# A change to a kernel

A Trainium2 kernel in raw Bass. Each change is traced through the code before it is run; then its result is given, and at the end why.

## The inputs

From the reference program:

~~~python
kernel_name = 'mk_macaron_d1_jaxref_r8_3975e0'
_drawn_inputs = setup_inputs
def setup_inputs(seed: int=0):
    np.random.seed(seed)
    _w = jnp.asarray
    def _L0_attn_setup():
        import jax, jax.numpy as jnp
        import numpy as np
        HEADS = 16
        KV_HEADS = 4
        DIM_HEAD = 128
        DIM = 256
        ROPE_BASE = 10000.0
        def rotate_half(t):
            t1, t2 = jnp.split(t, 2, axis=-1)
            return jnp.concatenate((-t2, t1), axis=-1)
        def apply_rotary(t, cos, sin):
            return t * cos + rotate_half(t) * sin
        key = jax.random.key(seed)
        ks = jax.random.split(key, 6)
        b, n = (4, 128)
        s = 1.0 / np.sqrt(DIM)
        x = jax.random.normal(ks[0], (b, n, DIM), dtype=jnp.float32)
        Wq = jax.random.normal(ks[1], (DIM, HEADS * DIM_HEAD), dtype=jnp.float32) * s
        Wk = jax.random.normal(ks[2], (DIM, KV_HEADS * DIM_HEAD), dtype=jnp.float32) * s
        Wv = jax.random.normal(ks[3], (DIM, KV_HEADS * DIM_HEAD), dtype=jnp.float32) * s
        Wo = jax.random.normal(ks[4], (HEADS * DIM_HEAD, DIM), dtype=jnp.float32) * s
        head_scale = 1.0 + 0.02 * jax.random.normal(ks[5], (1, HEADS, 1, 1), dtype=jnp.float32)
        return {'x': x, 'Wq': Wq, 'Wk': Wk, 'Wv': Wv, 'Wo': Wo, 'head_scale': head_scale}
    _L0_attn_in = _L0_attn_setup()
    def _L0_ffn_setup():
        import jax, jax.numpy as jnp
        import numpy as np
        D_MODEL = 256
        D_EXPERT = 1024
        EPS = 1e-08
        def ternary_quant(w):
            scale = jnp.mean(jnp.abs(w)) + EPS
            q = jnp.clip(jnp.round(w / scale), -1.0, 1.0) * scale
            return w + jax.lax.stop_gradient(q - w)
        key = jax.random.key(seed)
        k_x, k_up, k_gate, k_down = jax.random.split(key, 4)
        std_in = 1.0 / np.sqrt(D_MODEL)
        std_exp = 1.0 / np.sqrt(D_EXPERT)
        return {'x': jax.random.normal(k_x, (4, 256, D_MODEL), dtype=jnp.float32), 'W_up': jax.random.normal(k_up, (D_EXPERT, D_MODEL), dtype=jnp.float32) * std_in, 'W_gate': jax.random.normal(k_gate, (D_EXPERT, D_MODEL), dtype=jnp.float32) * std_in, 'W_down': jax.random.normal(k_down, (D_MODEL, D_EXPERT), dtype=jnp.float32) * std_exp}
    _L0_ffn_in = _L0_ffn_setup()
    _d = {'L0_attn_x': _L0_attn_in['x'], 'L0_attn_Wq': _L0_attn_in['Wq'], 'L0_attn_Wk': _L0_attn_in['Wk'], 'L0_attn_Wv': _L0_attn_in['Wv'], 'L0_attn_Wo': _L0_attn_in['Wo'], 'L0_attn_head_scale': _L0_attn_in['head_scale'], 'L0_ffn_W_up': _L0_ffn_in['W_up'], 'L0_ffn_W_gate': _L0_ffn_in['W_gate'], 'L0_ffn_W_down': _L0_ffn_in['W_down']}
    _x0 = _d['L0_attn_x']
    _d['L0_attn_x'] = jax.random.normal(jax.random.fold_in(jax.random.key(seed), 1), (16, 256, 256), dtype=_x0.dtype)
    del _x0
    return _d
def setup_inputs(seed=0):
    import zlib
    import numpy as np
    out = dict(_drawn_inputs(seed))
    spreads = {}
    factors = {}
    for name, (base, spread) in spreads.items():
        noise = np.random.default_rng([zlib.crc32(name.encode()), seed]).standard_normal(out[name].shape)
        drawn = base * np.exp(spread * noise) if base else spread * noise
        out[name] = jnp.asarray(drawn.astype(out[name].dtype))
    for name, factor in factors.items():
        out[name] = (out[name] * factor).astype(out[name].dtype)
    return out
~~~

## The kernel

This version passes the check below. Parts that the changes do not touch are left out, as marked.

~~~python
from contextlib import ExitStack
import numpy as np
import concourse.bass as bass
from concourse import mybir
F32 = mybir.dt.float32
F16 = mybir.dt.float16
ALU = mybir.AluOpType
ACT = mybir.ActivationFunctionType
AX = mybir.AxisListType
BATCH, SEQ, D = 16, 256, 256
HEADS, KV, DH = 16, 4, 128
E = 1024
TOK = BATCH * SEQ
P = 128
DC = D // P
FC = E // P
TILE = 512
TILES = TOK // TILE
SUB = TILE // P
PAIRS = HEADS // 2
STEPS = BATCH * PAIRS
EPS = 1e-5
LNS = 16.0
WTOP = 1024.0
WMIN = 1e-12
QS = 2.0 ** -7
VS = 2.0 ** -8
PS = 2.0 ** 12
HSC = 2.0 ** -5
MASKED = -1e36
def program(nc, x, wq, wk, wv, wo, hscale, wu, wg, wd, cos_t, sin_t, out):
    ctx = ExitStack()
    with ctx:
        def sb(name, shape, dt):
            return ctx.enter_context(nc.sbuf_tensor(name, shape, dt))
        def pb(name):
            return ctx.enter_context(nc.psum_tensor(name, [P, 512], F32))
        def sem(name):
            return ctx.enter_context(nc.semaphore(name))
        X = sb("X", [P, TOK // P * D], F32)
        XX = sb("XX", [P, BATCH * 2 * DC * SEQ], F16)
        XXB = XX[:, :].rearrange("p (b m) -> p b m", b=BATCH)
        NHL = sb("NHL", [P, 2, 2, 512], F16)
        NHL2 = sb("NHL2", [P, 2, 512], F16)
        TU = sb("TU", [P, DC, E], F16)
        TG = sb("TG", [P, DC, E], F16)
        TD = sb("TD", [P, FC, D], F16)
        WQH, WQL = (sb(n, [P, DC, HEADS * DH], F16) for n in ("WQH", "WQL"))
        WKH, WKL = (sb(n, [P, DC, KV * DH], F16) for n in ("WKH", "WKL"))
        WVH, WVL = (sb(n, [P, DC, KV * DH], F16) for n in ("WVH", "WVL"))
        WOH, WOL = (sb(n, [P, HEADS, D], F16) for n in ("WOH", "WOL"))
        ARENA = sb("ARENA", [P, 8192], F32)
        RQ, RO = ARENA[:, 0:4096], ARENA[:, 4096:8192]
        OH = ARENA[:, 0:2048].bitcast(F16)
        OL = ARENA[:, 2048:4096].bitcast(F16)
        XN7 = ARENA[:, 4096:5120].rearrange("p (t c s d) -> p t c s d", t=2, c=DC, s=2)
        IDF = sb("IDF", [P, P], F32)
        ONES = sb("ONES", [P, P], F32)
        MASK = sb("MASK", [P, 2 * P], F32)
        SCR = sb("SCR", [P, 9216], F32)
        RU, RG, RD = X[:, 4096:6144], X[:, 6144:8192], SCR[:, 4096:6144]
        RK, RV = SCR[:, 7168:8192], SCR[:, 8192:9216]
        def pieces(lo, hi, dt, b):
            a = SCR[:, lo:hi]
            return (a.bitcast(dt) if dt is not F32 else a).rearrange("p (b n) -> p b n", b=b)
        SG, H32 = pieces(0, 1024, F32, 2), pieces(1024, 2048, F32, 2)
        HH, HL = pieces(2048, 3072, F16, 4), pieces(3072, 4096, F16, 4)
        XN = SCR[:, 6144:7168].rearrange("p (t c s d) -> p t c s d", t=2, c=DC, s=2)
        M1, M2 = pieces(0, 1024, F32, 2), pieces(1024, 2048, F32, 2)
        QF, KF = pieces(3072, 4096, F32, 2), pieces(4096, 5120, F32, 2)
        VH, VL = (ARENA[:, lo:lo + 512].bitcast(F16).rearrange("p (g n) -> p g n", g=2) for lo in (6656, 7168))
        EX = SCR[:, 5632:7168].rearrange("p (b n) -> p b n", b=2)
        PR = ARENA[:, 5120:6656].bitcast(F16).rearrange("p (b n) -> p b n", b=2)
        PT = SCR[:, 7168:8704].bitcast(F16).rearrange("p (b k n) -> p b k n", b=2, k=12)
        XN2 = SCR[:, 8704:9216].rearrange("p (c s d) -> p c s d", c=DC, s=2)
        COS = sb("COS", [P, 256], F32)
        SIN = sb("SIN", [P, 256], F32)
        ST = sb("ST", [P, 4, 6], F32)
        MV = sb("MV", [P, 4, 2], F32)
        VE = sb("VE", [P, 4], F32)
        RSTD = sb("RSTD", [P, 4], F32)
        NB = sb("NB", [P, 4], F32)
        NEGHALF = sb("NEGHALF", [P, 4], F32)
        WARM = sb("WARM", [P, 2], F32)
        HS = sb("HS", [P, HEADS], F32)
        PSUMS = sb("PSUMS", [P, 4], F32)
        FSC = sb("FSC", [P, 4], F32)
        FHALF = sb("FHALF", [P, 4], F32)
        FNEG = sb("FNEG", [P, 4], F32)
        FREC = sb("FREC", [P, 4], F32)
        SU16 = sb("SU16", [P, 1], F32)
        CS = sb("CS", [P, 1], F32)
        CY0 = sb("CY0", [P, 1], F32)
        CY = sb("CY", [P, 1], F32)
        PMAX = sb("PMAX", [P, 16], F32)
        PM4 = sb("PM4", [P, P], F32)
        AMC = sb("AMC", [P, 1], F32)
        AMD = sb("AMD", [P, 4], F32)
        AMG = sb("AMG", [P, 4], F32)
        AREC = sb("AREC", [P, 4], F32)
        AFAC = sb("AFAC", [P, 4], F32)
        SCQ0 = sb("SCQ0", [P, 1], F32)
        SCQ = sb("SCQ", [P, 1], F32)
        CW0 = sb("CW0", [P, 1], F32)
        CW = sb("CW", [P, 1], F32)
        NM = sb("NM", [P, 2, 4], F32)
        RS = sb("RS", [P, 2, 4], F32)
        RI = sb("RI", [P, 2, 4], F32)
        bank = [pb(f"bank{i}") for i in range(8)]
        UB, GB, YB, TB = bank[0:2], bank[2:4], bank[4:6], bank[6:8]
        FTOT = [YB[i % 2][:, 0:1] for i in range(3)]
        AMAX = TB[1][:, 0:4]
        PJ, SBK, OB, WB, RB = bank[0:2], bank[2:4], (bank[4], bank[6]), bank[5], bank[7]
        xin = [sem(f"x_in{i}") for i in range(4)]
        ffn_raw = [sem(f"ffn_raw{i}") for i in range(3)]
        attn_raw, hs_in, tab_in = sem("attn_raw"), sem("hs_in"), sem("tab_in")
        consts = sem("consts_ready")
        neghalf = sem("neghalf_ready")
        ones = sem("ones_ready")
        f_part = [sem(f"f_partial{i}") for i in range(3)]
        tern = [sem(f"ternary_ready{i}") for i in range(3)]
        f_tot, f_sc, less = (sem(n) for n in ("f_total", "f_scales", "tern_cmp"))
        a_sc_dve = sem("a_scale_steps")
        hs_mul, a_part, a_tot, a_sc = sem("wo_head_scaled"), sem("a_partial"), sem("a_total"), sem("a_scales")
        a_turn, a_diag = sem("a_partial_turned"), sem("a_diagonal")
        w_hi, w_ready = sem("w_hi"), sem("attn_weights_ready")
        ln_st, ln_mv, ln_ve, ln_rs, ln_nb, ln_xn, ln_hi, ln_lo = (
            sem("ln_" + n) for n in ("stats", "meanvar", "vareps", "rstd", "bias", "xn", "hi", "lo"))
        ln_x = [sem(f"ln_turned{i}") for i in range(2)]
        ln_t0, ln_xh0, ln_xl0 = (sem("ln_first_" + n) for n in ("turned", "xh", "xl"))
        ff = [{n: sem(f"{n}_{l}") for n in ("u_done", "g_done", "silu_done", "h_done", "hh_done", "hl_done",
                                            "down_done", "y_done", "x_done")} for l in range(2)]
        half_done, out_done = sem("last_sums_half_done"), sem("out_done")
        proj, swap, mul, add, v_hi, v_lo = (
            sem(n) for n in ("proj_done", "rope_swapped", "rope_mul", "rope_add", "v_hi", "v_lo"))
        s_done, mx, ex, rcp, pn = (
            sem(n) for n in ("scores_done", "max_done", "exp_done", "recip_done", "probs_normed"))
        pt_t = [sem(f"probs_turned{i}") for i in range(2)]
        p_hi, p_lo, o_done, oh, ol = (
            sem(n) for n in ("probs_hi", "probs_lo", "o_done", "o_hi", "o_lo"))
        w_done, x2, a_st, a_mv, a_ve, a_rs, a_xn, a_hi, a_lo, a_x = (
            sem("at_" + n) for n in ("wo_done", "x2", "stats", "meanvar", "vareps", "rstd", "xn", "hi", "lo", "turned"))
        xv = x.rearrange("b (t p) d -> p (b t) d", p=P)
        ov = out.rearrange("b (t p) d -> p (b t) d", p=P)
        XV = X[:, :].rearrange("p (j d) -> p j d", d=D)
        def wait(eng, s, value):
            if not isinstance(value, int) or value > 0:
                eng.wait_ge(s, value)
        def wait_alone(eng, s, value):
            if not isinstance(value, int):
                value = eng.to_reg(value)
                eng.wait_ge(consts, 5)
            eng.wait_ge(s, value)
        BLOCKS = ((0, 128), (128, 384))
        flat = lambda a: a[:, :, :].rearrange("p c n -> p (c n)")
        CUTS = [(RQ, WQH, WQL, 1024, 0), (RK, WKH, WKL, 256, 1), (RV, WVH, WVL, 256, 2), (RO, WOH, WOL, 1024, 3)]
        CUT0 = 4
        LAG = 3
        EARLY = 3
        TERNARY = {-1: [(0, 0), (1, 0)], 0: [(0, 1), (1, 1), (0, 2)], 1: [(2, 0)], 2: [(2, 1), (1, 2)], 4: [(0, 3), (1, 3)],
                   5: [(2, 2)], 7: [(2, 3)]}
        ORDER = [q for f in TERNARY for q in TERNARY[f]]
        MAXIMA = {9: [(1, 0)], 13: [(0, 1)], 15: [(0, 0)], 18: [(2, 0), (3, 0)], 20: [(0, 2)], 21: [(3, 3)], 22: [(0, 3), (3, 1)],
                  29: [(3, 2)]}
        def quarter(i, q):
            raw, t = ((RU, TU), (RG, TG), (RD, TD))[i]
            if i < 2:
                cut = lambda a: a[:, :, q * 256:(q + 1) * 256]
                return cut(raw.rearrange("p (c e) -> p c e", c=DC)), cut(t)
            return raw[:, q * 512:(q + 1) * 512], flat(t)[:, q * 512:(q + 1) * 512]
        def real(b, i, lag):
            return not isinstance(b, int) or 0 <= PAIRS * b + i - lag < STEPS
        NORMS = {}
        def norm_job(q, tile, stats, bias, center, hi, lo):
            for work, piece in (("stats", stats), ("bias", bias), ("center", center), ("hi", hi), ("lo", lo)):
                NORMS.setdefault((work, piece), []).append((q, tile))
        norm_job(1, 1, -1, 1, 2, 3, 3)
        for n in range(1, TILES):
            at = FC * n
            if n < TILES - 1:
                norm_job(2 * n, n + 1, at, at + 2, at + 3, at + 3, at + 3)
                norm_job(2 * n + 1, n - 1, at + 4, at + 6, at + 7, at + 9, at + 9)
            else:
                norm_job(2 * n, n - 1, at + 3, at + 5, at + 6, at + 6, at + 7)
        def norms(work, n, f):
            return NORMS.get((work, FC * n + f), ())
        def turned_ahead(q):
            return (q + 1) % 2, q // 2
        def ends(b):
            return None if isinstance(b, int) and not 0 <= b - 2 < BATCH else b - 2
        def x_tile(n, part, c):
            return XXB[:, bass.ds(2 * n, 2), part * 512 + c * SEQ:part * 512 + (c + 1) * SEQ]
        def x_rows(b, part, c, lo=0, size=SEQ):
            return XX[:, bass.ds(b * 1024 + (part * 512 + c * SEQ + lo), size)]
        def batches(eng, body):
            body(0)
            body(1)
            with eng.Fori(2, BATCH) as b:
                body(b)
            body(BATCH)
        def for_tiles(eng, body):
            body(0)
            with eng.Fori(1, TILES) as n:
                body(n)
        block = ctx.enter_context(nc.Block())
        @block.sync
        def _(sp):
            sp.dma_start(XV[:, 0:4, :], xv[:, 0:4, :]).then_inc(xin[0], 16)
            sp.dma_start(RU, wu.rearrange("(c p) e -> p c e", p=P)).then_inc(ffn_raw[0], 16)
            sp.dma_start(RG, wg.rearrange("(c p) e -> p c e", p=P)).then_inc(ffn_raw[1], 16)
            sp.dma_start(RD, wd.rearrange("(c p) d -> p c d", p=P)).then_inc(ffn_raw[2], 16)
            sp.dma_start(XV[:, 4:8, :], xv[:, 4:8, :]).then_inc(xin[1], 16)
            sp.dma_start(XV[:, 8:12, :], xv[:, 8:12, :]).then_inc(xin[2], 16)
            sp.dma_start(RK, wk.rearrange("(c p) e -> p c e", p=P)).then_inc(attn_raw, 16)
            sp.dma_start(RV, wv.rearrange("(c p) e -> p c e", p=P)).then_inc(attn_raw, 16)
            sp.dma_start(RQ, wq.rearrange("(c p) e -> p c e", p=P)).then_inc(attn_raw, 16)
            sp.dma_start(RO, wo.rearrange("(h p) d -> p h d", p=P)).then_inc(attn_raw, 16)
            def turn_norm(q, tile, turned):
                if isinstance(q, int):
                    sp.wait_ge(ln_lo, q)
                else:
                    ready = sp.to_reg(q)
                    sp.wait_ge(consts, 5)
                    sp.wait_ge(ln_lo, ready)
                sp.dma_start_transpose(XX[:, bass.ds(tile * 2048, 2048)].rearrange("p (k n) -> p k n", n=P),
                                       NHL[:, :, :, :].rearrange("p t m n -> p (t m n)")).then_inc(ln_x[turned], 16)
            def turn_rows(e):
                if isinstance(e, int):
                    sp.wait_ge(a_lo, e + 1)
                else:
                    ready = sp.to_reg(e + 1)
                    sp.wait_ge(consts, 5)
                    sp.wait_ge(a_lo, ready)
                sp.dma_start_transpose(XX[:, bass.ds(e * 1024, 1024)].rearrange("p (k n) -> p k n", n=P),
                                       NHL2[:, :, :].rearrange("p m n -> p (m n)")).then_inc(a_x, 16)
            turn_norm(1, 1, 1)
            sp.wait_ge(tern[0], 4)
            sp.wait_ge(tern[1], 4)
            sp.dma_start(XV[:, 12:32, :], xv[:, 12:32, :]).then_inc(xin[3], 16)
            with sp.Fori(1, TILES - 1) as n:
                turn_norm(2 * n, n + 1, 0)
                turn_norm(2 * n + 1, n - 1, 1)
            turn_norm(2 * TILES - 2, TILES - 2, 0)
            def turn_probs(par):
                sp.dma_start_transpose(PT[:, par, :, :], PR[:, par, :]).then_inc(pt_t[par], 16)
            def batch(b):
                for i in range(PAIRS):
                    if real(b, i, 3):
                        e, par = PAIRS * b + i - 3, (i - 3) % 2
                        if isinstance(e, int):
                            sp.wait_ge(p_lo, e + 1)
                            wait(sp, o_done, e - 1)
                        else:
                            ready, used = sp.to_reg(e + 1), sp.to_reg(e - 1)
                            sp.wait_ge(consts, 5)
                            sp.wait_ge(p_lo, ready)
                            sp.wait_ge(o_done, used)
                        turn_probs(par)
                    if isinstance(b, int) and (b, i) == (0, 3):
                        turn_norm(2 * TILES - 1, TILES - 1, 1)
                    if i == 2 and ends(b) is not None:
                        turn_rows(ends(b))
            batches(sp, batch)
            turn_rows(BATCH - 1)
            with sp.Fori(0, TILES - 1) as n:
                sp.wait_ge(ff[1]["x_done"], n * SUB + SUB)
                sp.dma_start(ov[:, bass.ds(n * SUB, SUB), :], XV[:, bass.ds(n * SUB, SUB), :]).then_inc(out_done, 16)
            for half in range(2):
                j = TOK // P - SUB + 2 * half
                sp.wait_ge(ff[1]["x_done"], j + 2)
                sp.dma_start(ov[:, j:j + 2, :], XV[:, j:j + 2, :]).then_inc(out_done, 16)
            sp.wait_ge(out_done, 16 * (TILES + 1))
        @block.gpsimd
        def _(gp):
            gp.memset(NEGHALF[:, :], -0.5).then_inc(neghalf, 1)
            gp.memset(PMAX[:, :], 0.0).then_inc(consts, 1)
            gp.memset(IDF[:, :], 0.0).then_inc(consts, 1)
            gp.memset(MASK[:, :], 0.0).then_inc(consts, 1)
            gp.wait_ge(consts, 3)
            gp.affine_select(out=IDF[:, :], in_=IDF[:, :], compare_op=ALU.not_equal, fill=1.0, base=0,
                             pattern=[[-1, P]], channel_multiplier=1).then_inc(consts, 1)
            gp.affine_select(out=MASK[:, P:2 * P], in_=MASK[:, P:2 * P], compare_op=ALU.is_ge, fill=MASKED, base=0,
                             pattern=[[-1, P]], channel_multiplier=1).then_inc(consts, 1)
            gp.memset(ONES[:, :], 1.0).then_inc(ones, 1)
            gp.memset(PM4[:, :], 0.0).then_inc(ones, 1)
            def rstd(q):
                wait(gp, ln_xn, 4 * q)
                wait_alone(gp, ln_mv, 4 * q + 4)
                gp.tensor_scalar(VE[:, :], MV[:, :, 1], 1.0 / LNS ** 2, EPS / LNS ** 2, ALU.mult, ALU.add).then_inc(ln_ve, 1)
                gp.wait_ge(ln_ve, q + 1)
                gp.tensor_tensor(RSTD[:, :], VE[:, :], NEGHALF[:, :], ALU.pow).then_inc(ln_rs, 1)
            def piece(layer, n, f):
                s = ff[layer]
                gp.wait_ge(s["hh_done"], FC * n + f + 1)
                gp.tensor_tensor(HL[:, f % 4, :], H32[:, f % 2, :], HH[:, f % 4, :], ALU.subtract).then_inc(s["hl_done"], 1)
                if layer == 0:
                    for q, _ in norms("stats", n, f):
                        rstd(q)
                if layer == 1 and isinstance(n, int) and (n, f) == (0, EARLY):
                    rows_rstd(BATCH - 1)
            def ffn(layer, n):
                for f in range(EARLY if layer == 1 and isinstance(n, int) and n == 0 else 0, FC):
                    piece(layer, n, f)
            def rope_add(r, m, dst, scored):
                wait(gp, s_done, scored)
                gp.wait_ge(mul, r + 1)
                gp.tensor_tensor(dst, M1[:, m, :], M2[:, m, :], ALU.add).then_inc(add, 1)
            def rows_rstd(e):
                wait_alone(gp, a_mv, 2 * e + 2)
                gp.tensor_scalar(VE[:, 0:2], MV[:, 0:2, 1], 1.0 / LNS ** 2, EPS / LNS ** 2, ALU.mult, ALU.add).then_inc(a_ve, 1)
                gp.wait_ge(a_ve, e + 1)
                gp.tensor_tensor(RSTD[:, 0:2], VE[:, 0:2], NEGHALF[:, 0:2], ALU.pow).then_inc(a_rs, 1)
            def norm(e, par):
                wait_alone(gp, rcp, e + 1)
                for hh in range(2):
                    for blk, (lo, hi) in enumerate(BLOCKS):
                        c, lo, hi = 2 * hh + blk, 384 * hh + lo, 384 * hh + hi
                        last = gp.tensor_scalar(EX[:, par, lo:hi], EX[:, par, lo:hi], RI[:, par, c:c + 1], PS, ALU.mult, ALU.mult)
                last.then_inc(pn, 1)
            def batch(b):
                for i in range(PAIRS):
# ... lines 322 to 324 left out
                    if real(b, i, 0):
                        if k == 0:
                            if isinstance(b, int) and b + i == 0:
                                gp.wait_ge(ff[0]["down_done"], FC * TILES - 2)
                            rope_add(r - 1, 1 - m, KF[:, g, :], 8 * u - 8)
                        if isinstance(b, int) and b + i == 0:
                            gp.wait_ge(ff[0]["down_done"], FC * TILES)
                        rope_add(r, m, QF[:, i % 2, :], 2 * t - 2)
                    if real(b, i, 2):
                        norm(t - 2, i % 2)
                    if i == 0 and ends(b) is not None:
                        rows_rstd(ends(b))
                    if isinstance(b, int) and b == BATCH and 3 <= i < 3 + EARLY:
# ... lines 338 to 348 left out
        def _(act):
# ... lines 350 to 352 left out
            def first_hi():
                for c in range(DC):
                    act.wait_ge(ln_t0, c + 1)
                    act.copy(x_tile(0, 0, c), TB[c][:, :].rearrange("p (t n) -> p t n", t=2)).then_inc(ln_xh0, 1)
            def norm_center(q, tile):
                act.wait_ge(ln_nb, q)
                if q == 1:
                    act.wait_ge(ln_t0, DC)
                else:
                    act.wait_ge(ln_lo, q - 1)
                for s in range(SUB):
                    act.activation(XN[:, s // 2, :, s % 2, :], X[:, tile * (SUB * D) + s * D:tile * (SUB * D) + (s + 1) * D].rearrange("p (c d) -> p c d", c=DC),
                                   ACT.Identity, bias=NB[:, s:s + 1], scale=RSTD[:, s:s + 1]).then_inc(ln_xn, 1)
            def norm_hi(q, turned, times, rows=XN):
                act.wait_ge(ln_xn, 4 * q + 4)
                wait(act, ln_x[turned], 16 * times)
                act.copy(NHL[:, :, 0, :], rows.rearrange("p t c s d -> p t (c s d)")).then_inc(ln_hi, 1)
            def high(layer, n, f):
                s = ff[layer]
                j = FC * n + f
                act.wait_ge(s["h_done"], j + 1)
                wait(act, s["down_done"], j - 3)
                act.copy(HH[:, f % 4, :], H32[:, f % 2, :]).then_inc(s["hh_done"], 1)
            def piece(layer, n, f):
                s = ff[layer]
                j = FC * n + f
                if layer == 1 and isinstance(n, int) and j == 0:
# ... lines 380 to 383 left out
                if layer == 0 and n + f == 0:
                    act.wait_ge(ffn_raw[2], 16)
                    act.activation(flat(TD), RD, ACT.Abs, accum_out=PSUMS[:, 2:3]).then_inc(f_part[2], 1)
                if f > 0:
                    high(layer, n, f - 1)
                elif not isinstance(n, int) or n > 0:
                    high(layer, n - 1, FC - 1)
                if layer == 0:
# ... lines 392 to 398 left out
            def ffn(layer, n):
                for f in range(EARLY if layer == 1 and isinstance(n, int) and n == 0 else 0, FC):
                    piece(layer, n, f)
            def weights(n, f):
                h = FC * n + f - 10
                if 0 <= h < HEADS // 2:
# ... lines 405 to 407 left out
                    for h in range(2 * h, 2 * h + 2):
                        act.mul(RO[:, h * D:(h + 1) * D], RO[:, h * D:(h + 1) * D], HS[:, h:h + 1]).then_inc(hs_mul, 1)
                for i, piece in enumerate((2, 2, 5, 6)):
                    if n >= CUT0 and f == piece:
                        act.wait_ge(a_sc, 1)
# ... lines 413 to 415 left out
            def rows_hi(e):
                act.wait_ge(a_xn, 2 * e + 2)
                wait(act, a_x, 16 * e)
                act.copy(NHL2[:, 0, :], XN2.rearrange("p c s d -> p (c s d)")).then_inc(a_hi, 1)
# ... lines 420 to 430 left out
            def rope_swap(r, m):
                wait(act, add, r - 1)
                for d, s in ((0, 64), (64, 0)):
                    last = act.copy(M2[d:d + 64, m, :], PJ[m][s:s + 64, :])
                last.then_inc(swap, 1)
            def batch(b):
                for i in range(PAIRS):
                    g, k = divmod(i, 4)
                    u, t = 2 * b + g, PAIRS * b + i
                    if real(b, i, 0):
                        r, m = 5 * u + 1 + k, (5 * g + 1 + k) % 2
                        if k == 0:
                            act.wait_ge(proj, 6 * u + 1)
                            if isinstance(b, int) and b + i == 0:
                                act.wait_ge(ff[0]["hl_done"], FC * TILES - 1)
                            rope_swap(r - 1, 1 - m)
                        act.wait_ge(proj, 6 * u + 2 + k)
                        if isinstance(b, int) and b + i == 0:
                            act.wait_ge(ff[0]["hl_done"], FC * TILES)
                        rope_swap(r, m)
                        if isinstance(b, int) and b + i == 0:
                            act.activation(WARM[:, 1:2], NEGHALF[:, 0:1], ACT.Exp)
                    if real(b, i, 2):
                        e, par = t - 2, i % 2
                        wait(act, p_lo, e - 1)
                        for hh in range(2):
                            act.wait_ge(mx, 2 * e + hh + 1)
                            for blk, (lo, hi) in enumerate(BLOCKS):
                                c = 2 * hh + blk
                                last = act.activation(EX[:, par, 384 * hh + lo:384 * hh + hi], SBK[hh][:, lo:hi], ACT.Exp, bias=NM[:, par, c:c + 1],
# ... lines 461 to 471 left out
                    if real(b, i, 5):
# ... lines 473 to 475 left out
                        act.mul(OH[:, h:h + 2 * SEQ], OB[(i - 5) % 2][:, :], 1.0 / PS).then_inc(oh, 1)
                    if i == 2 and ends(b) is not None:
                        rows_hi(ends(b))
                    if isinstance(b, int) and b == BATCH and 2 <= i < 2 + EARLY:
# ... lines 480 to 486 left out
        def _(pe):
            def first_turn():
                for s in range(SUB):
                    pe.wait_ge(ln_xn, s + 1)
                for c in range(DC):
                    for s in range(SUB):
                        last = pe.transpose(TB[c][:, s * P:(s + 1) * P], XN[:, s // 2, c, s % 2, :], IDF[:, :])
                    last.then_inc(ln_t0, 1)
            def keep_warm(times):
                for _ in range(times):
                    pe.matmul(GB[1][:, 0:P], IDF[:, :], IDF[:, :], start=True, stop=True)
            def total(i):
                if i == 0:
                    pe.wait_ge(ones, 1)
                if i == 2:
                    pe.wait_ge(f_sc, 1)
                pe.wait_ge(f_part[i], 1)
                pe.matmul(FTOT[i], ONES[:, :], PSUMS[:, i:i + 1], start=True, stop=True).then_inc(f_tot, 1)
            def largest():
                pe.wait_ge(ones, 2)
                pe.wait_ge(a_part, 11)
                pe.transpose(TB[0][:, 0:P], PM4[:, :], IDF[:, :]).then_inc(a_turn, 1)
            def largest_everywhere():
                pe.wait_ge(a_diag, 2)
                pe.matmul(AMAX, ONES[:, :], AMD[:, :], start=True, stop=True).then_inc(a_tot, 1)
            def up(layer, n, f):
                s = ff[layer]
                j = FC * n + f
                making = layer == 0 and isinstance(n, int) and n == 0 and f % 2 == 0
# ... lines 516 to 531 left out
                    pe.wait_ge(ex, 2 * STEPS - 1 + j)
                for a in range(2):
                    for c in range(DC):
                        last = pe.matmul(GB[f % 2][:, :], TG[:, c, f * P:(f + 1) * P], x_tile(n, a, c),
                                         start=a + c == 0, stop=a + c == 2)
                last.then_inc(s["g_done"], 1)
            def down(layer, n, f):
                s = ff[layer]
                j = FC * n + f
                pe.wait_ge(s["hl_done"], j + 1)
                if f == 0:
                    wait(pe, s["x_done"], SUB * n - SUB // 2 if not isinstance(n, int) or n > 0 else 0)
                if isinstance(n, int) and n == 0:
                    if layer == 0 and f % 2 == 0:
                        pe.wait_ge(tern[2], f // 2 + 1)
                    if layer == 1 and f == 0:
                        pe.wait_ge(x2, 2 * BATCH)
                for sub in range(SUB):
                    if f == 0 and sub == SUB // 2:
                        wait(pe, s["x_done"], SUB * n)
                    for a, hs in enumerate((HH, HL)):
                        last = pe.matmul(YB[sub // 2][:, (sub % 2) * D:(sub % 2 + 1) * D], hs[:, f % 4, sub * P:(sub + 1) * P],
                                         TD[:, f, :], start=f == 0 and a == 0 and sub % 2 == 0,
                                         stop=f == FC - 1 and a == 1, skip_group_check=True)
                    if layer == 1 and isinstance(n, int) and (n, f, sub) == (TILES - 1, FC - 1, 1):
                        last.then_inc(half_done, 1)
                last.then_inc(s["down_done"], 1)
            def pairs(dst, lh, ll, rh, rl, n, start, stop):
                todo = [(l, r, c) for l, r in ((lh, rh), (lh, rl), (ll, rh)) for c in range(n)]
                for x, (l, r, c) in enumerate(todo):
                    last = pe.matmul(dst, l(c), r(c), start=start and x == 0, stop=stop and x == len(todo) - 1,
                                     skip_group_check=True)
                return last
            def project_qk(dst, wh, wl, h0, b):
                for hh in range(2):
                    w = slice((h0 + hh) * DH, (h0 + hh + 1) * DH)
                    last = pairs(dst[:, hh * SEQ:(hh + 1) * SEQ], lambda c: wh[:, c, w], lambda c: wl[:, c, w],
                                 lambda c: x_rows(b, 0, c), lambda c: x_rows(b, 1, c), DC, hh == 0, hh == 1)
                last.then_inc(proj, 1)
            def ffn(layer, n, prev, first=0):
                for f in range(first, FC):
                    up(layer, n, f)
                    if layer == 0 and isinstance(n, int) and n + f == 0:
                        total(2)
                    if layer == 0 and (n, f) == (CUT0 - 1, FC - 1):
                        largest()
                    if layer == 0 and (n, f) == (CUT0, 0):
                        largest_everywhere()
                    if layer == 0 and isinstance(n, int) and (n, f) == (TILES - 1, FC - 1):
                        pe.wait_ge(w_ready, 4 * len(CUTS))
                        pe.wait_ge(ff[0]["silu_done"], FC * TILES - 1)
                        pe.wait_ge(ln_x[1], 16 * (TILES - 1))
                        project_qk(PJ[0], WKH, WKL, 0, 0)
                    if f >= LAG:
                        down(layer, n, f - LAG)
                    elif prev:
                        down(layer, n - 1, f + FC - LAG)
            pe.wait_ge(consts, 5)
            keep_warm(20)
# ... lines 591 to 593 left out
            total(1)
            ffn(0, 0, False)
            for n in range(1, TILES):
                if n == 1:
                    pe.wait_ge(ln_x[1], 16)
                else:
                    pe.wait_ge(ln_x[0], 16 * (n - 1))
                ffn(0, n, True)
            def project_v(dst, b, g):
                for j in range(2):
                    w = slice(g * 256, g * 256 + 256)
                    last = pairs(dst[:, j * 256:(j + 1) * 256], lambda c: x_rows(b, 0, c, j * P, P), lambda c: x_rows(b, 1, c, j * P, P),
                                 lambda c: WVH[:, c, w], lambda c: WVL[:, c, w], DC, j == 0, j == 1)
                last.then_inc(proj, 1)
            def scores(t, i, u):
                pe.wait_ge(add, 5 * u + i % 4 + 2)
                g, kv = i // 4, i % 4 // 2
                for hh in range(2):
                    wait(pe, ex, 2 * t + hh - 1)
                    bk = SBK[hh]
                    for blk, (lo, hi) in enumerate(BLOCKS):
                        last = pe.matmul(bk[:, lo:hi], QF[:, i % 2, hh * SEQ + blk * P:hh * SEQ + (blk + 1) * P],
                                         KF[:, g, kv * SEQ:kv * SEQ + hi - lo], start=blk == 0, stop=blk == 1,
                                         skip_group_check=True)
                    last.then_inc(s_done, 1)
            def values(t, i, u, done):
# ... lines 620 to 625 left out
                for hh in range(2):
                    ph, pl = (PT[:, i % 2, b0 + 3 * hh:b0 + 3 * hh + 3, :].rearrange("p k n -> p (k n)") for b0 in (0, 6))
                    o = hh * SEQ
                    pairs(ob[:, o:o + 256], lambda c: v[0][0], lambda c: v[1][0],
                          lambda c: ph[:, 0:256], lambda c: pl[:, 0:256], 1, hh == 0, False)
                    last = pairs(ob[:, o + 128:o + 256], lambda c: v[0][1], lambda c: v[1][1],
                                 lambda c: ph[:, 256:384], lambda c: pl[:, 256:384], 1, False, hh == 1)
                last.then_inc(o_done, 1)
            def output(b, i):
                pe.wait_ge(ol, PAIRS * (b - 1) + i + 1)
                if i == 0:
                    wait(pe, x2, 2 * (b - 1))
                for h in (2 * i, 2 * i + 1):
                    for j in range(2):
                        rows = slice(h * SEQ + j * P, h * SEQ + (j + 1) * P)
                        last = pairs(WB[:, j * 256:(j + 1) * 256], lambda c: OH[:, rows], lambda c: OL[:, rows],
                                     lambda c: WOH[:, h, :], lambda c: WOL[:, h, :], 1, h == 0 and j == 0, h == HEADS - 1 and j == 1)
                if i == PAIRS - 1:
                    last.then_inc(w_done, 1)
            def batch(b):
                for i in range(PAIRS):
# ... lines 647 to 649 left out
                    if real(b, i, 0):
                        r, m = 5 * u + 1 + k, (5 * g + 1 + k) % 2
                        if k == 0 and (not isinstance(b, int) or b + i > 0):
                            wait(pe, mul, r - 2)
                            project_qk(PJ[1 - m], WKH, WKL, 2 * g, b)
                        wait(pe, mul, r - 1)
                        if isinstance(b, int) and b + i == 0:
                            pe.wait_ge(ff[0]["silu_done"], FC * TILES)
                        project_qk(PJ[m], WQH, WQL, 8 * g + 2 * k, b)
                        if isinstance(b, int) and b + i == 0:
                            for f in range(FC - LAG, FC):
                                down(0, TILES - 1, f)
                    if real(b, i, 2):
                        scores(t - 2, (i - 2) % PAIRS, unit(2))
                    if isinstance(b, int) and b == BATCH:
                        for pair in {2: (2, 3), 3: (4,), 4: (5,)}.get(i, ()):
                            output(b, pair)
                    if isinstance(b, int) and (b, i) == (BATCH, 3):
                        up(1, 0, 1)
                    if real(b, i, 5):
                        if isinstance(b, int) and (b, i) == (0, 5):
                            pe.wait_ge(ln_x[1], 16 * TILES)
                        values(t - 5, (i - 5) % PAIRS, unit(5), 16 * (4 * b + (i - 5) // 2 + 1))
                    if isinstance(b, int) and b == BATCH and i in (2, 4):
                        if i == 2:
                            pe.wait_ge(a_x, 32)
                        up(1, 0, i - 2)
                    if real(b, i, 0) and k == 3:
                        wait(pe, v_lo, u)
                        if isinstance(b, int) and b == 0:
                            pe.wait_ge(ln_x[0], 16 * (TILES - 1))
                        project_v(RB, b, g)
                    if not isinstance(b, int) or 0 < b < BATCH or b == BATCH and i in (0, 1, 6, 7):
                        output(b, i)
            batches(pe, batch)
            ffn(1, 0, False, EARLY)
            with pe.Fori(1, TILES) as n:
                pe.wait_ge(a_x, 32 * n + 32)
                ffn(1, n, True)
            for f in range(FC - LAG, FC):
                down(1, TILES - 1, f)
        @block.vector
        def _(ve):
            def stats(q, tile):
                for s in range(SUB):
                    ve.bn_stats(ST[:, s, :], X[:, bass.ds(tile * (SUB * D) + s * D, D)]).then_inc(ln_st, 1)
                for s in range(SUB):
                    wait_alone(ve, ln_st, 4 * q + s + 1)
                    ve.bn_aggr(MV[:, s, :], ST[:, s, :]).then_inc(ln_mv, 1)
            def center(q, tile, rows=XN):
                ve.wait_ge(ln_rs, q + 1)
                if isinstance(q, int) and q == 1:
                    ve.wait_ge(ln_t0, DC)
                else:
                    wait(ve, ln_lo, q - 1)
                for s in range(SUB):
                    ve.tensor_scalar(rows[:, s // 2, :, s % 2, :], X[:, bass.ds(tile * (SUB * D) + s * D, D)].rearrange("p (c d) -> p c d", c=DC),
                                     MV[:, s, 0:1], RSTD[:, s:s + 1], ALU.subtract, ALU.mult).then_inc(ln_xn, 1)
            def first_lo():
                for c in range(DC):
                    ve.wait_ge(ln_xh0, c + 1)
                    ve.tensor_tensor(x_tile(0, 1, c), TB[c][:, :].rearrange("p (t n) -> p t n", t=2), x_tile(0, 0, c),
                                     ALU.subtract).then_inc(ln_xl0, 1)
            def norm_lo(q, rows=XN):
                ve.wait_ge(ln_hi, q)
                ve.tensor_tensor(NHL[:, :, 1, :], rows.rearrange("p t c s d -> p t (c s d)"), NHL[:, :, 0, :],
                                 ALU.subtract).then_inc(ln_lo, 1)
            def residual(layer, tile):
                s = ff[layer]
                last = layer == 1 and isinstance(tile, int) and tile == TILES - 1
                if last:
                    ve.wait_ge(half_done, 1)
                else:
                    ve.wait_ge(s["down_done"], FC * tile + FC)
                for sub in range(SUB):
                    if last and sub == 2:
                        ve.wait_ge(s["down_done"], FC * TILES)
                    rows = X[:, bass.ds(tile * (SUB * D) + sub * D, D)]
                    ve.scalar_tensor_tensor(rows, YB[sub // 2][:, (sub % 2) * D:(sub % 2 + 1) * D], CY[:, 0:1], rows,
                                            ALU.mult, ALU.add).then_inc(s["x_done"], 1)
            def norm_bias(q):
                ve.wait_ge(ln_rs, q + 1)
                ve.scalar_tensor_tensor(NB[:, :], MV[:, :, 0], -1.0, RSTD[:, :], ALU.mult, ALU.mult).then_inc(ln_nb, 1)
            def piece(layer, n, f, prev):
                s = ff[layer]
                j = FC * n + f
                ve.wait_ge(s["silu_done"], j + 1)
                ve.wait_ge(s["g_done"], j + 1)
                wait(ve, s["hl_done"], j - 1)
                ve.scalar_tensor_tensor(H32[:, f % 2, :], SG[:, f % 2, :], CS[:, 0:1], GB[f % 2][:, :],
                                        ALU.mult, ALU.mult).then_inc(s["h_done"], 1)
                if layer == 0 and n == 0 and f in TERNARY:
                    ternary(f)
                if layer == 1 and isinstance(n, int) and n == 0:
                    last_rows(f)
                if layer == 0:
                    for q, _ in norms("lo", n, f):
                        norm_lo(q)
                if f == LAG - 1 and prev:
                    residual(layer, n - 1)
                if layer == 0:
                    for q, tile in norms("stats", n, f):
                        if tile < n:
                            ve.wait_ge(s["x_done"], SUB * tile + SUB)
                        stats(q, tile)
                    for q, _ in norms("bias", n, f):
                        norm_bias(q)
                    weights(n, f)
            def ffn(layer, n, prev):
                for f in range(EARLY if layer == 1 and isinstance(n, int) and n == 0 else 0, FC):
                    piece(layer, n, f, prev)
            def weights(n, f):
                piece = FC * n + f
                for w, part in MAXIMA.get(piece, ()):
# ... lines 764 to 766 left out
                    ve.tensor_reduce(PMAX[:, 4 * part + w:4 * part + w + 1], (RQ, RK, RV, RO)[w][:, part * 1024:(part + 1) * 1024],
                                     AX.X, ALU.max, apply_absolute_value=True).then_inc(a_part, 1)
                if piece == max(MAXIMA):
                    ve.wait_ge(a_part, 10)
# ... lines 771 to 774 left out
                if (n, f) == (CUT0, 0):
                    scales()
                for i, at in enumerate((2, 5, 6, 7)):
                    if n >= CUT0 and f == at:
                        raw, hi, lo, size, c = CUTS[i]
# ... lines 780 to 783 left out
            def ternary(f):
                if f == -1:
                    for i in range(2):
                        ternary_scale(i)
                        ternary_piece(i, 0)
                        if i == 0:
                            first_lo()
                else:
                    for i, q in TERNARY[f]:
                        ternary_piece(i, q)
                if f == 0:
                    ternary_scale(2)
            def ternary_piece(i, q):
                raw, t = quarter(i, q)
                ve.tensor_scalar(t, raw, FNEG[:, i:i + 1], None, ALU.is_lt).then_inc(less, 1)
                ve.wait_ge(less, ORDER.index((i, q)) + 1)
                ve.scalar_tensor_tensor(t, raw, FHALF[:, i:i + 1], t, ALU.is_gt, ALU.subtract).then_inc(tern[i], 1)
# ... lines 801 to 819 left out
            def diagonal():
                ve.wait_ge(a_turn, 1)
                ve.tensor_reduce(AMC[:, :], TB[0][:, 0:P], AX.X, ALU.max).then_inc(a_diag, 1)
                ve.wait_ge(a_diag, 1)
                ve.tensor_scalar(AMD[:, :], IDF[:, 0:4], AMC[:, 0:1], None, ALU.mult).then_inc(a_diag, 1)
            def scales():
                ve.wait_ge(a_tot, 1)
                ve.tensor_scalar(AMG[:, :], AMAX, WMIN, None, ALU.max).then_inc(a_sc_dve, 1)
                ve.wait_ge(a_sc_dve, 1)
                ve.reciprocal(AREC[:, :], AMG[:, :])
                ve.tensor_tensor(SCQ0[:, :], AMG[:, 0:1], AMG[:, 1:2], ALU.mult)
                ve.tensor_tensor(CW0[:, :], AMG[:, 2:3], AMG[:, 3:4], ALU.mult).then_inc(a_sc_dve, 1)
                ve.wait_ge(a_sc_dve, 2)
                ve.tensor_scalar(SCQ[:, :], SCQ0[:, :], -DH ** -0.5 / (WTOP * LNS * QS) ** 2, None, ALU.mult)
                ve.tensor_scalar(CW[:, :], CW0[:, :], 1.0 / (VS * WTOP * LNS * WTOP), None, ALU.mult)
                ve.tensor_scalar(AFAC[:, :], AREC[:, :], WTOP, None, ALU.mult).then_inc(a_sc, 1)
# ... lines 836 to 848 left out
            def rope_mul(r, m):
                wait(ve, add, r - 1)
                ve.wait_ge(swap, r + 1)
                two = lambda a: a.rearrange("p (h n) -> p h n", h=2)
                for dst, src, tb in ((M1[:, m, :], PJ[m][:, :], COS), (M2[:, m, :], M2[:, m, :], SIN)):
                    last = ve.tensor_tensor(two(dst), two(src), tb[:, :].unsqueeze(1).to_broadcast([P, 2, SEQ]), ALU.mult)
                last.then_inc(mul, 1)
            def batch(b):
                for i in range(PAIRS):
                    g, k = divmod(i, 4)
                    u, t = 2 * b + g, PAIRS * b + i
                    r, m = 5 * u + 1 + k, (5 * g + 1 + k) % 2
                    if i == 0 and ends(b) is not None:
                        rows_residual(ends(b))
                    if k == 0 and real(b, i, 0):
                        rope_mul(r - 1, 1 - m)
                    if real(b, i, 2):
                        e, par = t - 2, i % 2
                        for hh in range(2):
                            wait_alone(ve, s_done, 2 * e + hh + 1)
                            for blk, (lo, hi) in enumerate(BLOCKS):
                                c = 2 * hh + blk
                                last = ve.tensor_tensor_reduce(SBK[hh][:, lo:hi], SBK[hh][:, lo:hi], MASK[:, 256 - (hi - lo):256],
# ... lines 872 to 890 left out
                    if k == 3 and real(b, i, 0):
                        ve.wait_ge(v_hi, u + 1)
                        ve.scalar_tensor_tensor(VL[:, g, :], RB[:, :], VS, VH[:, g, :], ALU.mult, ALU.subtract).then_inc(v_lo, 1)
                    if i == 2 and ends(b) is not None:
                        rows_lo(ends(b))
                    if i == 1 and ends(b) is not None:
                        rows_center(ends(b))
                    if i == 0 and ends(b) is not None:
                        rows_stats(ends(b))
                    if isinstance(b, int) and b == BATCH and 3 <= i < 3 + EARLY:
# ... lines 901 to 903 left out
                    if isinstance(b, int) and (b, i) == (0, 1):
                        ve.wait_ge(ff[0]["x_done"], SUB * TILES)
                        stats(2 * TILES - 1, TILES - 1)
                    if isinstance(b, int) and (b, i) == (0, 2):
                        center(2 * TILES - 1, TILES - 1, XN7)
            def rows_residual(e):
                ve.wait_ge(w_done, e + 1)
                for j in range(2):
                    rows = X[:, bass.ds(e * (2 * D) + j * D, D)]
                    ve.scalar_tensor_tensor(rows, WB[:, j * 256:(j + 1) * 256], CW[:, 0:1], rows, ALU.mult, ALU.add).then_inc(x2, 1)
            def rows_stats(e):
                for j in range(2):
                    wait_alone(ve, x2, 2 * e + j + 1)
                    ve.bn_stats(ST[:, j, :], X[:, bass.ds(e * (2 * D) + j * D, D)]).then_inc(a_st, 1)
                for j in range(2):
                    wait_alone(ve, a_st, 2 * e + j + 1)
                    ve.bn_aggr(MV[:, j, :], ST[:, j, :]).then_inc(a_mv, 1)
            def rows_center(e):
                ve.wait_ge(a_rs, e + 1)
                wait(ve, a_lo, e)
                for j in range(2):
                    ve.tensor_scalar(XN2[:, :, j, :], X[:, bass.ds(e * (2 * D) + j * D, D)].rearrange("p (c d) -> p c d", c=DC),
                                     MV[:, j, 0:1], RSTD[:, j:j + 1], ALU.subtract, ALU.mult).then_inc(a_xn, 1)
            def rows_lo(e):
                ve.wait_ge(a_hi, e + 1)
                ve.tensor_tensor(NHL2[:, 1, :], XN2.rearrange("p c s d -> p (c s d)"), NHL2[:, 0, :],
                                 ALU.subtract).then_inc(a_lo, 1)
            def last_rows(f):
                if f == EARLY + 1:
                    rows_center(BATCH - 1)
                if f == EARLY + 3:
                    rows_lo(BATCH - 1)
# ... lines 936 to 942 left out
def rotary_tables():
    inv = (1.0 / np.float32(10000.0) ** (np.arange(0, DH, 2, dtype=np.float32) / np.float32(DH))).astype(np.float32)
    ang = (np.arange(SEQ, dtype=np.float32)[None, :] * inv[:, None]).astype(np.float32)
    c, s = np.cos(ang), np.sin(ang)
    c, s = np.float32(QS) * c.astype(np.float32), np.float32(QS) * s.astype(np.float32)
    return np.concatenate([c, c]), np.concatenate([-s, s])
def kernel(**inputs):
# ... lines 950 to 961 left out
    for name, a in data.items():
        arrays["in_" + name] = np.ascontiguousarray(a)
        args.append(nc.dram_tensor("in_" + name, a.shape, mybir.dt.from_np(a.dtype), kind="ExternalInput").ap())
    args.append(nc.dram_tensor("out", (BATCH, SEQ, D), F32, kind="ExternalOutput").ap())
# ... lines 966 to 968 left out
~~~

## The check

Each version is built for the chip and then run in the instruction-level simulator with its race detector on. The run must end, and the outputs must be finite and agree with the reference within bounds. A version can fail by a data race, a semaphore race, a deadlock, NaN or inf, wrong values, a read of memory that it has not written, or a refusal by the build. The simulator fills memory that was never written with NaN and refuses most reads of bytes that still belong to an earlier tile.

## Change 1, to the kernel above

~~~diff
--- before.py
+++ after.py
@@ -130,7 +130,7 @@
         ln_t0, ln_xh0, ln_xl0 = (sem("ln_first_" + n) for n in ("turned", "xh", "xl"))
         ff = [{n: sem(f"{n}_{l}") for n in ("u_done", "g_done", "silu_done", "h_done", "hh_done", "hl_done",
                                             "down_done", "y_done", "x_done")} for l in range(2)]
-        half_done, out_done = sem("last_sums_half_done"), sem("out_done")
+        rows_summed, out_done = sem("last_rows_summed"), sem("out_done")
         proj, swap, mul, add, v_hi, v_lo = (
             sem(n) for n in ("proj_done", "rope_swapped", "rope_mul", "rope_add", "v_hi", "v_lo"))
         s_done, mx, ex, rcp, pn = (
@@ -265,11 +265,10 @@
             with sp.Fori(0, TILES - 1) as n:
                 sp.wait_ge(ff[1]["x_done"], n * SUB + SUB)
                 sp.dma_start(ov[:, bass.ds(n * SUB, SUB), :], XV[:, bass.ds(n * SUB, SUB), :]).then_inc(out_done, 16)
-            for half in range(2):
-                j = TOK // P - SUB + 2 * half
-                sp.wait_ge(ff[1]["x_done"], j + 2)
-                sp.dma_start(ov[:, j:j + 2, :], XV[:, j:j + 2, :]).then_inc(out_done, 16)
-            sp.wait_ge(out_done, 16 * (TILES + 1))
+            for j in range(TOK // P - SUB, TOK // P):
+                sp.wait_ge(ff[1]["x_done"], j + 1)
+                sp.dma_start(ov[:, j, :], XV[:, j, :]).then_inc(out_done, 16)
+            sp.wait_ge(out_done, 16 * (TILES - 1 + SUB))
         @block.gpsimd
         def _(gp):
             gp.memset(NEGHALF[:, :], -0.5).then_inc(neghalf, 1)
@@ -553,9 +552,16 @@
                         last = pe.matmul(YB[sub // 2][:, (sub % 2) * D:(sub % 2 + 1) * D], hs[:, f % 4, sub * P:(sub + 1) * P],
                                          TD[:, f, :], start=f == 0 and a == 0 and sub % 2 == 0,
                                          stop=f == FC - 1 and a == 1, skip_group_check=True)
-                    if layer == 1 and isinstance(n, int) and (n, f, sub) == (TILES - 1, FC - 1, 1):
-                        last.then_inc(half_done, 1)
                 last.then_inc(s["down_done"], 1)
+            def last_downs():
+                s = ff[1]
+                for sub in range(SUB):
+                    for f in range(FC - LAG, FC):
+                        pe.wait_ge(s["hl_done"], FC * (TILES - 1) + f + 1)
+                        for a, hs in enumerate((HH, HL)):
+                            last = pe.matmul(YB[sub // 2][:, (sub % 2) * D:(sub % 2 + 1) * D], hs[:, f % 4, sub * P:(sub + 1) * P],
+                                             TD[:, f, :], start=False, stop=f == FC - 1 and a == 1, skip_group_check=True)
+                    last.then_inc(rows_summed, 1)
             def pairs(dst, lh, ll, rh, rl, n, start, stop):
                 todo = [(l, r, c) for l, r in ((lh, rh), (lh, rl), (ll, rh)) for c in range(n)]
                 for x, (l, r, c) in enumerate(todo):
@@ -686,8 +692,7 @@
             with pe.Fori(1, TILES) as n:
                 pe.wait_ge(a_x, 32 * n + 32)
                 ffn(1, n, True)
-            for f in range(FC - LAG, FC):
-                down(1, TILES - 1, f)
+            last_downs()
         @block.vector
         def _(ve):
             def stats(q, tile):
@@ -717,13 +722,11 @@
             def residual(layer, tile):
                 s = ff[layer]
                 last = layer == 1 and isinstance(tile, int) and tile == TILES - 1
-                if last:
-                    ve.wait_ge(half_done, 1)
-                else:
+                if not last:
                     ve.wait_ge(s["down_done"], FC * tile + FC)
                 for sub in range(SUB):
-                    if last and sub == 2:
-                        ve.wait_ge(s["down_done"], FC * TILES)
+                    if last:
+                        ve.wait_ge(rows_summed, sub + 1)
                     rows = X[:, bass.ds(tile * (SUB * D) + sub * D, D)]
                     ve.scalar_tensor_tensor(rows, YB[sub // 2][:, (sub % 2) * D:(sub % 2 + 1) * D], CY[:, 0:1], rows,
                                             ALU.mult, ALU.add).then_inc(s["x_done"], 1)
~~~

### Trace

1. The hunks, in order.
- Hunk 1 renames the semaphore `half_done` to `rows_summed`; the number of semaphores is unchanged.
- Hunk 2 (sync queue) replaces two stores of two row blocks by four stores of one block, `ov[:, j, :]` from `XV[:, j, :]`, j = 28..31. It touches `ff[1]["x_done"]` and the final `out_done` count.
- Hunk 3 (TensorE) drops the `half_done` increment in `down` and adds `last_downs`: sub outer, f = 5..7 inner. It writes `YB[0]`, `YB[1]` (bank4, bank5), reads `HH`, `HL`, `TD`, waits on `hl_done` and increments `rows_summed`.
- Hunk 4 calls `last_downs()` in place of `down(1, 7, f)` for f = 5, 6, 7.
- Hunk 5 (VectorE `residual`) waits `rows_summed >= sub + 1` before each read of `YB` for the last tile of layer 1.

2. Constants: TOK = 4096, TILES = 8, SUB = 4, FC = 8, LAG = 3, D = 256. `YB = bank[4:6]`, each [128, 512] fp32, 2 KiB per partition, one bank. Sub 0 owns bank4 columns 0:256, sub 1 bank4 columns 256:512, sub 2 bank5 columns 0:256, sub 3 bank5 columns 256:512. All of them span the 128 partitions.

3. Hunk 2, counts. The loop `sp.Fori(0, TILES - 1)` issues 7 stores, 112 on `out_done`. Four more give 64, total 176, and `16 * (TILES - 1 + SUB)` = 16 × 11 = 176. Only the full total is waited on, so partial counts of different DMAs cannot meet it early. The `x_done` waits are 29, 30, 31, 32. VectorE increments `x_done` once per sub, 28 after tile 6, then 29 after the write of block 28, up to 32 after block 31. Each store reads the block whose write produced that count. Both sides are [128, 256] fp32 with a contiguous last dim, SBUF to DRAM from the sync queue, and blocks 28..31 are each stored once. This hunk holds.

4. Waits and increments removed with the three `down(1, 7, f)` calls. With f = 5..7 the `f == 0` waits and the `n == 0` waits never applied. The wait `hl_done >= j + 1` was 62, 63, 64; `last_downs` has `FC * (TILES - 1) + f + 1` = 62, 63, 64 as well. The increments of `down_done` to 62, 63, 64 are gone, so `ff[1]["down_done"]` stops at 56 + 5 = 61.

5. Does anything wait on `ff[1]["down_done"]` above 61? ScalarE `high`: `wait(act, s["down_done"], j - 3)`, largest j = 63, value 60, reached. VectorE `residual(1, 6)` waits 8 × 6 + 8 = 56, reached. For tile 7 `if not last:` skips the wait of 64, given the integer tile that the old `half_done` path also needed. The GpSimd waits are on `ff[0]`. The call of the last residual is in left-out lines, as are parts of ScalarE `piece`; they are not guessed at. No printed wait is left unmet.

6. Are `HH` and `HL` slots intact when read in the new order? f = 5, 6, 7 use slots 1, 2, 3, written for j = 61, 62, 63. No piece follows j = 63, so no printed line rewrites them. `hl_done >= j + 1` follows `gp.wait_ge(s["hh_done"], ...)`, so both halves are written before the matmuls. Sub 0 waits for 62, 63, 64. `hl_done` 64 needs `high` at j = 63, which needs `down_done` 60, from `down(1, 7, 3)`, issued before `last_downs`. No cycle arises.

7. Accumulation flags. `down(1, 7, 0)` sets `start` for sub 0 and sub 2 at a = 0, once per bank, and subs 1 and 3 use disjoint columns without it. `last_downs` uses `start=False` throughout, so every region receives f = 0..7 with both a, 16 matmuls, and `stop` on f = 7, a = 1. The order within one region is unchanged, so the sums match the passing code.

8. `rows_summed`: only TensorE increments it, attached to the last matmul of each sub, values 1..4. The Trainium skill, "PSUM — Partial Sum Buffer", states that matmuls start and complete in program order, so value sub + 1 means that sub's region is complete. Each wait is met by one definite increment, which rules out a semaphore race here.

9. Is the VectorE read of `YB` kept apart from TensorE writes to the same bank? TensorE order in `last_downs`: six matmuls into bank4 0:256, `rows_summed` = 1; six into bank4 256:512, = 2; six into bank5 0:256, = 3; six into bank5 256:512, = 4. After sub 0 the `hl_done` waits are already met, so nothing holds TensorE, and it waits on no VectorE semaphore in this function.
- Sub 0: `ve.wait_ge(rows_summed, 1)`, then `scalar_tensor_tensor` reads `YB[0][:, 0:256]`, bank4. TensorE is then writing `YB[0][:, 256:512]`, bank4, all four quadrants. No line orders the read against those six matmuls in either direction.
- Sub 1: waits 2, reads bank4 while TensorE writes bank5; different banks.
- Sub 2: waits 3, reads bank5 0:256 while TensorE writes bank5 256:512; the same overlap as sub 0.
- Sub 3: waits 4, TensorE has finished.

10. Do disjoint columns save it? The same page states that two engines on one bank and quadrant collide even at disjoint columns, that colliding readers mostly get wrong data, and that PSUM is to be guarded by bank and quadrant, not by address. The old code did that: `half_done` fired after sub 1 of f = 7, the last write to bank4, and subs 2 and 3 waited for `down_done` 64. The change lowers the guard to half a bank. This is a PSUM bank conflict between a TensorE write and a VectorE read.

11. Neighbours. Before `last_downs` on TensorE stands `down(1, 7, 4)`, same engine, in order. On VectorE the last residual writes `X` blocks 28..31, each a separate block, read afterwards only by the stores of step 3. The name `half_done` no longer appears in the printed lines. Operands of the new matmuls are those of `down`: fp16 SBUF inputs, 256 fp32 output columns in one bank, all legal.

12. Weighing. The build should accept the kernel, counts agree, no printed wait hangs, and the sums are unchanged. The one fault is the unordered pair on bank4, VectorE reading sub 0 and TensorE writing sub 1, met first, then its twin on bank5. The order is missing on every schedule, and the check counts a PSUM bank conflict as a data race. The forecast is a data race reported at the last tile of layer 1.

Verdict before the run: it fails with a data race (chance of passing: 7 in 100).

### Result

The version failed with a data race.

~~~text
PsumBankConflict: PSUM bank conflict (core 0): DVE READ(bank4) and the earlier PE WRITE(bank4) both use PSUM bank 4, partitions 0-31, and nothing orders them: the earlier instruction is PE instruction #7965 and engine DVE is only synchronized with PE instructions through #7959.
Prior Instruction I-5341 :  PE Matmult out=[dt.float32@bank4_set+256:[[512, 128], [1, 256]]] in=[dt.float16@TD_set+1792:[[2048, 128], [1, 256]], dt.float16@SCR_set+7808:[[18432, 128], [1, 128]]] start_tensor_calc=False stop_tensor_calc=True tile_size=(128, 128) tile_position=(0, 0)  update:S[last_rows_summed]++1
Current Instruction I-6837 : DVE TensorScalarPtr wait:S[last_rows_summed]>=1 out=[dt.float32@X_set+7168:[[8192, 128], [1, 256]]] in=[dt.float32@bank4_set:[[512, 128], [1, 256]], dt.float32@CY_set:[[1, 128], [1, 1]], dt.float32@X_set+7168:[[8192, 128], [1, 256]]] op0=AluOpType.mult reverse0=False op1=AluOpType.add reverse1=False apply_transpose=False is_tensor_scalar_addr=False is_scalar_tensor_tensor=True is_tensor_tensor_scan=False negate_second_output=False  update:S[x_done_1]++1
~~~

## Trying a fix

Step 9 found it: I-6837 reads sub 0 of bank4 after `rows_summed` 1, ordered only through PE #7959; PE #7965, six matmuls later, writes column 256. Each read must wait for its whole bank: count 2 for bank4, and 4 for bank5, where the slip repeats.

~~~diff
--- before.py
+++ after.py
@@ -727,5 +727,5 @@
                 for sub in range(SUB):
                     if last:
-                        ve.wait_ge(rows_summed, sub + 1)
+                        ve.wait_ge(rows_summed, sub // 2 * 2 + 2)
                     rows = X[:, bass.ds(tile * (SUB * D) + sub * D, D)]
                     ve.scalar_tensor_tensor(rows, YB[sub // 2][:, (sub % 2) * D:(sub % 2 + 1) * D], CY[:, 0:1], rows,
~~~

The waits become 2, 2, 4, 4, so each read follows the last write to its bank, and TensorE can only be in bank5 while bank4 is read. `last_downs` waits on no VectorE count, so no cycle forms, and all four increments still occur. Increments 3 and 4 follow the counted ones on the same engine. The four single-block stores remain; the remaining risk lies in left-out lines and the new stores, which the first run may not have reached. Chance of passing: 92 in 100.

The patched version passed the check.

The run confirms that waits of 2, 2, 4, 4 satisfy the check in the simulator (the patched version was not run on a chip). The patch cures the fault: each read follows the last write to its bank. It gives up the start of subs 0 and 2 before subs 1 and 3 are summed; the sub-outer order and the four stores stay. Those hunks were not tested one by one.

## Why change 1 failed

The deciding rule comes from the Trainium skill, "PSUM — Partial Sum Buffer": two engines must not access one bank and quadrant at once, even at disjoint columns. Before the change `half_done`, fired after the last write to bank4, and the wait for `down_done` 64 protected these reads.

By that page a run on the chip would go wrong when the accesses overlap: `PSUM_COLLISION`, status 1004, and mostly wrong reads (not run on a chip).

The trace in hindsight. Step 9 decided it, and it holds: it placed subs 0 and 1 in bank4 and found the read behind `rows_summed` 1 unordered. Step 10, which also holds, supplied the bank and quadrant rule.

Steps 5 and 6 rested on left-out lines: the call of the last residual with an integer tile, and the call of `high` for j = 63. The message shows a `residual` read waiting on `last_rows_summed`, which settles the first. The patched version also ends `down_done` at 61 and keeps the four stores, which settles in the simulator that no left-out wait hangs.

To carry over. When a change makes the signal between matmuls and a PSUM reader finer, map each signalled region to its bank, and check that every TensorE write to that bank and quadrant, not only those to the reader's own columns, is ordered either before the read or after it.
